# A change to a kernel

A Trainium2 kernel in raw Bass. Each change is traced through the code before it is run; then its result is given, and at the end why.

## The inputs

From the reference program:

~~~python
kernel_name = 'mk_conv_attn_hybrid_d2_conv_nhwc128_8b78d5'
~~~

The reference program's inputs, by name, type and shape:

~~~text
x: float32 [4, 32, 128, 128]
L0_conv_key_w: float32 [1, 16, 16, 9, 2]
L0_conv_key_skip_w: float32 [1, 16]
L0_conv_key_skip_b: float32 [16]
L0_conv_query_w: float32 [1, 16, 16, 9, 2]
L0_conv_query_skip_w: float32 [1, 16]
L0_conv_query_skip_b: float32 [16]
L0_conv_value_w: float32 [1, 16, 16, 9, 2]
L0_conv_value_skip_w: float32 [1, 16]
L0_conv_value_skip_b: float32 [16]
L0_conv_proj_w: float32 [16, 1, 32, 17, 2]
L0_conv_proj_skip_w: float32 [16, 1]
L0_conv_proj_skip_b: float32 [1]
L0_conv_norm1_g: float32 [1]
L0_conv_norm1_b: float32 [1]
L0_conv_attn_norm_g: float32 [1]
L0_conv_attn_norm_b: float32 [1]
L0_conv_norm2_g: float32 [1]
L0_conv_norm2_b: float32 [1]
L0_conv_mixer_w1: float32 [1, 1, 32, 17, 2]
L0_conv_mixer_skip_w1: float32 [1, 1]
L0_conv_mixer_skip_b1: float32 [1]
L0_conv_mixer_norm_g1: float32 [1]
L0_conv_mixer_norm_b1: float32 [1]
L0_conv_mixer_w2: float32 [1, 1, 32, 17, 2]
L0_conv_mixer_skip_w2: float32 [1, 1]
L0_conv_mixer_skip_b2: float32 [1]
L0_conv_mixer_norm_g2: float32 [1]
L0_conv_mixer_norm_b2: float32 [1]
L0_conv_mixer_out_g: float32 [1]
L0_conv_mixer_out_b: float32 [1]
L1_attn_rotation_params: float32 [16384]
L1_attn_entangle_params: float32 [16384]
L1_attn_Wq: float32 [128, 128]
L1_attn_Wk: float32 [128, 128]
L1_attn_Wv: float32 [128, 128]
L1_ffn_router_w: float32 [128, 8]
L1_ffn_router_b: float32 [8]
L1_ffn_expert_w: float32 [8, 128, 128]
L1_ffn_expert_b: float32 [8, 128]
~~~

## The kernel

This version passes the check below. Parts that the changes do not touch are left out, as marked.

~~~python
from contextlib import ExitStack
import numpy as np
import concourse.bass as bass
from concourse import mybir
F32 = mybir.dt.float32
F32R = mybir.dt.float32r
F16 = mybir.dt.float16
ALU = mybir.AluOpType
ACT = mybir.ActivationFunctionType
AX = mybir.AxisListType
P = 128
NB, NT, NH, NW = 4, 32, 128, 128
NI = NB * NT
HEADS = 16
# ... lines 15 to 17 left out
FM = 2 * K17
ROWS = 2 * K17
NM = ROWS * K17
MT = [(m, min(P, NM - m)) for m in range(0, NM, P)]
LOWT = 4
HC = 34
GRP = 4
# ... lines 25 to 29 left out
PIX = NH * NW
# ... lines 31 to 36 left out
EXPERTS = 8
SCALARS = ['L0_conv_norm1_g', 'L0_conv_norm1_b', 'L0_conv_attn_norm_g', 'L0_conv_attn_norm_b',
# ... lines 39 to 42 left out
def tables():
# ... lines 44 to 49 left out
    idft[:K17] = np.cos(2 * np.pi * k * n.T / P)
    idft[K17:FM] = np.sin(2 * np.pi * k * n.T / P)
    twice = np.where(np.arange(P) % K17 > 0, 2.0, 1.0)[:, None]
    batch = np.kron(np.eye(NB), np.ones((NT, NT))) / NT
    low = np.zeros((ROWS, K17))
    low[0:8, 1:9] = 2
# ... lines 56 to 63 stand in the diff
    var[:, 1:, 0, 0] = 0.5
    tie = np.arange(EXPERTS)[None, :] < np.arange(EXPERTS)[:, None]
    axis = np.full(P, P ** -0.5)
    axis[P - 1] -= 1.0
    house = np.eye(P) - 2.0 / (axis @ axis) * np.outer(axis, axis)
    house[:, P - 1] = 0.0
    pick = np.zeros((P, 2))
    pick[P - 1, 0] = 1.0
    def on_all(a):
        return np.broadcast_to(a.reshape(1, -1), (P, a.size))
    three = np.zeros((P, 3, P))
# ... lines 75 to 81 stand in the diff
        where[name] = (at, at + a.shape[1])
        at += a.shape[1]
    return np.concatenate([a for _, a in parts], 1).astype(np.float32), where
class Names(dict):
    def __getattr__(self, name):
# ... lines 87 to 92 left out
    def step(self, ins):
        ins.then_inc(self.sem, 1)
        self.n += 1
        self.eng.wait_ge(self.sem, self.off + self.n)
    def enter(self, it, per):
        self.before, self.per = self.n, per
# ... lines 99 to 103 left out
def reached(eng, sem, value):
    if not (isinstance(value, int) and value <= 0):
        eng.wait_ge(sem, value)
def over(ap, axis, n):
    shape = list(ap.shape)
    return ap.unsqueeze(axis).to_broadcast(shape[:axis] + [n] + shape[axis:])
def semaphores(nc, held, stage, names):
    made = {n: nc.alloc_semaphore(f"{stage}_{n}") for n in names.split()}
    held.extend(made.values())
    return Names(made)
def memory(nc, ctx, where):
    m = Views()
    def sb(scope, name, shape, dtype=F32):
        return scope.enter_context(nc.sbuf_tensor(name, shape, dtype))
# ... lines 118 to 120 left out
    m.ident = keep[:, 0:P]
    m.tie = keep[:, slice(*where['tie'])].rearrange("p (i j) -> p i j", i=EXPERTS)
    m.house = keep[:, slice(*where['house'])]
    m.pick = keep[:, slice(*where['pick'])]
# ... lines 125 to 128 left out
    m.col = small[:, 144:176]
    m.gram = small[:, 176:208]
    m.pair = [ctx.enter_context(nc.psum_tensor(f"banks_{i}", [P, 1024], F32))[:, :] for i in range(4)]
    m.ps = [m.pair[i // 2][:, i % 2 * 512:i % 2 * 512 + 512] for i in range(8)]
    shared = sb(ctx, "row_stats_and_image_stage", [P, 2 * GRP * NW])
    m.st = shared[:, 0:6 * NI].rearrange("p (t s) -> p t s", s=6)
    with ExitStack() as l0:
# ... lines 136 to 138 left out
        def tab(name, rows=P):
# ... lines 140 to 143 left out
        m.rows, m.cols, m.batch, m.low, m.var = tab('rows', FM), tab('cols', FM), tab('batch'), tab('low'), tab('var')
        pair = sb(l0, "pair", [P, 2, 2 * NM])
        m.wraw = pair[0:64, 0, :].rearrange("p (r k c) -> p r k c", r=ROWS, c=2)
        m.weff = pair[0:64, 1, :].rearrange("p (c m) -> p c m", c=2)
        m.feat = pair[:, 0, :].rearrange("p (x y) -> p x y", x=FM)
# ... lines 149 to 160 left out
        m.modes = sb(l0, "modes", [P, 2, NM])
        r = sb(l0, "transposed", [P, 1920])
        m.turned = r[:, :]
        m.modesT = r[:, 0:1280].rearrange("p (k c t) -> p k c t", k=5, c=2)
        m.wT = r[:, 1280:1920].rearrange("p (k c h) -> p k c h", k=5, c=2)
# ... lines 166 to 181 left out
    m.threes = m.coef.rearrange("p x y -> p (x y)")[:, 0:3 * P]
    m.three = m.threes.rearrange("p (j h) -> p j h", j=3)[0:3 * FM]
    m.square = m.a[:, :, :].rearrange("p a b -> p (a b)")[:, 0:FM * FM]
    m.spreadc, m.shift, m.row8 = m.turned[:, 1408:1536], m.turned[:, 1536:1664], m.turned[0:1, 1664:1792]
    m.slots = b[:, 8448:8448 + SLOTS * GRP * NW].rearrange("p (s t w) -> p s t w", s=SLOTS, t=GRP)
# ... lines 187 to 195 stand in the diff
                               for i in range(3))
    m.dcq = b[0:1, 12804:13316].rearrange("p (h s) -> p h s", h=HEADS)
    m.dck = b[0:1, 13316:15364].rearrange("p (h t) -> p h t", h=HEADS)
    m.wk = b[:, 15364:16384]
    m.zprod = [v.rearrange("p (k h t) -> p k h t", k=4, h=4)
# ... lines 201 to 212 left out
        m.wt = sb(l1, "weights", [P, 2, QW])
        m.wH = sb(l1, "weights_high", [P, DEEP, QW], F16)
        m.wL = sb(l1, "weights_low", [P, DEEP, QW], F16)
        m.oS = sb(l1, "sums", [P, QW])
# ... lines 217 to 235 left out
        m.both = sb(l1, "both_maps", [P, 3 * D])
# ... lines 237 to 251 left out
        m.pb = sb(l2, "scaled", [P, 3, 4, D])
        m.half = sb(l2, "scaled_halves", [P, 2, 2, D])
        m.one = sb(l2, "scaled_sum", [P, 2, D])
# ... lines 255 to 266 left out
def stage_tokens(nc, held, m, ins, const):
    s = semaphores(nc, held, "tokens", "dft tables x0 x1 x2 x3 weights cleared scalars v sums averaged added rooted split "
# ... lines 269 to 280 left out
    inside, mean, var, rstd, _ = m.norms
    wide = m.wide
    ready, shift = wide[:, 0:P], wide[:, P:2 * P]
    sq = wide[:, 0:2 * P].rearrange("p (g q e) -> p g q e", g=32, q=4)
    per = 6
    rounds = FQ // per
    chunks = [(0, 6), (6, 18), (18, 42), (42, 66)]
    with nc.Block() as block:
        @block.sync
        def _(sp):
            for g in range(NG):
                if g >= SLOTS:
                    sp.wait_ge(s.first, g - SLOTS + 1)
                sp.dma_start(m.slots[:, g % SLOTS], cols[:, g * GRP:g * GRP + GRP, :]).then_inc(slot[g % SLOTS], 16)
                if g in (3, 6, 9, 12):
                    q = g // 3 - 1
# ... lines 297 to 303 stand in the diff
            pool.tensor_copy(m.rowsH, m.three).then_inc(s.split, 1)
            pool.tensor_copy(m.colsH, m.cols).then_inc(s.split, 1)
            pool.wait_ge(s.split, 2)
            pool.tensor_tensor(m.rowsL, m.three, m.rowsH, ALU.subtract).then_inc(s.split, 1)
            pool.tensor_tensor(m.colsL, m.cols, m.colsH, ALU.subtract).then_inc(s.split, 1)
            pool.wait_ge(s.split, 4)
        @block.scalar
        def _(act):
            def scalar(i):
                src = ins[SCALARS[i]]
                if len(src.shape) == 2:
                    src = src.rearrange("a b -> (a b)")
                act.dma_start(m.sc[:, i:i + 1], src.partition_broadcast(P)).then_inc(s.scalars, 16)
            def conv(i):
# ... lines 318 to 320 left out
                if n == 'proj':
                    w = ins['L0_conv_proj_w'][:, 0]
                    act.dma_start(m.wraw[48:64, 0:16], w[:, 0:16]).then_inc(s.weights, 16)
                    act.dma_start(m.wraw[48:64, K17 + 1:ROWS], w[:, 31:15:-1]).then_inc(s.weights, 16)
# ... lines 325 to 328 left out
                act.dma_start(m.wraw[16 * i:16 * i + 16, 0:8, 0:9], w[:, 0:8]).then_inc(s.weights, 16)
                act.dma_start(m.wraw[16 * i:16 * i + 16, K17 + 1:K17 + 9, 0:9], w[:, 15:7:-1]).then_inc(s.weights, 16)
# ... lines 331 to 334 left out
            act.wait_ge(s.cleared, 1)
            with nc.allow_non_contiguous_dma(reason="skip weights and biases, a few numbers"):
                for g in range(NG):
                    act.wait_ge(s.first, g + 1)
                    act.copy(m.half33[:, g * GRP:g * GRP + GRP, :],
                             m.ps[g % 4][:, 0:GRP * FQ].rearrange("p (t x) -> p t x", t=GRP)).then_inc(s.copied, 1)
# ... lines 341 to 344 left out
                    if g == 28:
                        act.wait_ge(s.added, 1)
                        act.activation(rstd, var, ACT.Sqrt).then_inc(s.rooted, 1)
                    if g == 30:
                        act.wait_ge(s.added, 2)
                        act.activation(m.col[:, 4:5], m.col[:, 3:4], ACT.Sqrt).then_inc(s.rooted, 1)
# ... lines 351 to 359 left out
            act.wait_ge(s.weights, 16 * 8)
            act.wait_ge(s.scalars, 16 * (len(SCALARS) + 7))
        @block.tensor
        def _(pe):
            pe.wait_ge(s.dft, 16)
            for g in range(NG):
# ... lines 366 to 371 left out
                if g == 25:
                    pe.wait_ge(s.tables, 48)
                    pe.wait_ge(s.sums, 1)
                    pe.matmul(m.ps[4][:, 0:32], m.batch, total, start=True, stop=True).then_inc(s.averaged, 1)
                if g == 27:
                    pe.wait_ge(s.sums, 2)
                    pe.matmul(m.ps[5][:, 0:32], m.batch, var, start=True, stop=True).then_inc(s.averaged, 1)
            pe.wait_ge(s.spread, 1)
            pe.matmul(m.ps[6][:, 0:NB], ready, m.ident[:, 0:P:NT], start=True, stop=True)
            pe.matmul(m.ps[6][:, NB:2 * NB], shift, m.ident[:, 0:P:NT], start=True, stop=True).then_inc(s.picked, 1)
# ... lines 382 to 393 left out
        def _(vec):
# ... lines 395 to 401 left out
            vec.tensor_reduce(total, pairs[:, :, :, :, 1], AX.XY, ALU.add).then_inc(s.sums, 1)
# ... lines 403 to 412 left out
            vec.tensor_scalar(var, m.ps[5][:, 0:32], EPS, None, ALU.add).then_inc(s.added, 1)
# ... lines 414 to 416 left out
            vec.tensor_copy(shift.rearrange("p (g k) -> p g k", k=4), over(mean, 2, 4)).then_inc(s.spread, 1)
# ... lines 418 to 434 left out
            vec.wait_ge(s.copied, NG)
# ... lines 436 to 455 left out
def load_mixer(eng, m, ins, i, sem):
    w = ins[f'L0_conv_mixer_w{i}'][0, 0]
    eng.dma_start(m.mixw[:, 0:16], w[0:16].partition_broadcast(P)).then_inc(sem, 16)
    eng.dma_start(m.mixw[:, K17 + 1:ROWS], w[31:15:-1].partition_broadcast(P)).then_inc(sem, 16)
def form_modes(vec, c, feat, modes, k):
    f = feat.rearrange("p (a x) (b y) -> p a x b y", a=2, b=2)
    cc, cs, sc, ss = (f[:, a, 0:K17, b, 0:K17] for a in (0, 1) for b in (0, 1))
    re, im = (modes[:, i].rearrange("p (r k) -> p r k", r=ROWS) for i in (0, 1))
    vec.tensor_tensor(re[:, 0:K17], cc, ss, ALU.subtract)
    vec.tensor_tensor(re[:, K17:ROWS], cc, ss, ALU.add)
    vec.tensor_tensor(im[:, K17:ROWS], sc, cs, ALU.subtract)
    c.step(vec.scalar_tensor_tensor(out=im[:, 0:K17], in0=sc, scalar=-1.0, in1=cs, op0=ALU.mult, op1=ALU.subtract))
def stage_modes(nc, held, m):
    s = semaphores(nc, held, "modes", "v modes weights high turned copied gram")
    R2 = 2.0 ** 0.5
    wt = m.weff.rearrange("p c (r k) -> p c r k", r=ROWS)
# ... lines 472 to 479 stand in the diff
    with nc.Block() as block:
        @block.vector
        def _(vec):
            c = Chain(vec, s.v)
            wre, wim = wt[:, 0], wt[:, 1]
# ... lines 485 to 487 left out
            pi, ni = wim[0:48, 1:9, 0], wim[0:48, K17 + 1:K17 + 9, 0]
            even, odd = m.spare[0:48, 0:8], m.spare[0:48, 8:16]
            vec.tensor_tensor(even, pr, nr, ALU.add)
            c.step(vec.tensor_tensor(odd, pi, ni, ALU.subtract))
            vec.tensor_scalar(pr, even, 0.5, None, ALU.mult)
            vec.tensor_scalar(nr, even, 0.5, None, ALU.mult)
# ... lines 494 to 504 stand in the diff
            c.step(vec.tensor_scalar(h[:, :, 0:K33:32], f[:, :, 0:K33:32], by, R2, ALU.mult, ALU.mult))
            c.step(vec.tensor_scalar(h[:, 0, :], f[:, 0, :], by, R2, ALU.mult, ALU.mult))
            c.step(vec.tensor_scalar(h[:, 0, 0:K33:32], f[:, 0, 0:K33:32], by, None, ALU.mult))
            c.step(vec.memset(h[:, 32:66:33, :], 0.0))
            a1, a2, a3, a4 = (m.spare[:, 16 + 32 * i:48 + 32 * i] for i in range(4))
# ... lines 510 to 535 left out
        def _(pe):
            for i, bank in enumerate(banks):
                if i == 0:
                    pe.wait_ge(s.weights, 1)
                if bank[0][4] == 'modes':
                    pe.wait_ge(s.modes, 1)
# ... lines 542 to 544 left out
                mm.then_inc(s.turned, 1)
            pe.wait_ge(s.high, 1)
            for r, cs in enumerate(hbanks):
# ... lines 548 to 551 left out
                mm.then_inc(s.turned, 1)
            for k in range(HC):
                pe.wait_ge(s.copied, len(banks) + k // 4 + 1)
# ... lines 555 to 557 left out
        def _(act):
            for i, bank in enumerate(banks):
                act.wait_ge(s.turned, i + 1)
                for j, (_, n, dst, wide, _) in enumerate(bank):
                    ins = act.copy(dst, m.ps[i % NBK][0:n, j * P:j * P + wide])
                ins.then_inc(s.copied, 1)
            for r, cs in enumerate(hbanks):
                i = len(banks) + r
                act.wait_ge(s.turned, i + 1)
                act.copy(m.gramT[:, cs[0]:cs[-1] + 1, :].rearrange("p c t -> p (c t)"),
                         m.ps[i % NBK][:, 0:P * len(cs)]).then_inc(s.copied, 1)
def stage_weights(nc, held, m):
    s = semaphores(nc, held, "weights", "v")
    w = weight_views(m)
    with nc.Block() as block:
        @block.scalar
        def _(act):
            for g in range(16, 32):
                act.activation(m.a[:, :, g * 4:g * 4 + 4], m.a[:, :, g * 4:g * 4 + 4], ACT.Identity,
                               bias=m.back[:, g:g + 1], scale=m.rstd[:, g:g + 1])
        @block.vector
        def _(vec):
            c = Chain(vec, s.v)
# ... lines 581 to 599 stand in the diff
            vec.tensor_tensor(w.t3, pi, vi, ALU.mult)
            c.step(vec.tensor_tensor(w.t4, pr, pw, ALU.add))
            vec.tensor_tensor(w.t1, w.t1, w.t2, ALU.add)
            c.step(vec.tensor_tensor(w.t4, w.t4, vi, ALU.mult))
            vec.tensor_tensor(w.ur, w.t1, w.t3, ALU.subtract)
# ... lines 605 to 611 left out
            vec.tensor_scalar(w.cg, w.cg, 64.0, None, ALU.mult)
            c.step(vec.tensor_tensor(w.cm, sk[:, 32:48], sk[:, 48:64], ALU.mult))
            aq, ak = w.sum[0:1, 0, 0:16], w.sum[0:1, 0, 16:32]
            bq, bk = m.biases[0:1, 0:16], m.biases[0:1, 16:32]
            c.step(vec.scalar_tensor_tensor(out=w.r1[0:1], in0=aq, scalar=64.0, in1=bk, op0=ALU.mult, op1=ALU.mult))
# ... lines 617 to 623 stand in the diff
    w = Views()
    w.sum = m.wk[:, 0:240].rearrange("p (k h) -> p k h", k=5)
# ... lines 626 to 653 stand in the diff
            c.step(vec.tensor_tensor(m.score, m.ps[0][:, :].rearrange("p (h s) -> p h s", h=HEADS), m.score, ALU.add))
            c.step(vec.tensor_reduce(w.r1, m.score, AX.X, ALU.max))
            vec.tensor_tensor(m.score, m.score, over(w.r1, 2, NT), ALU.subtract).then_inc(s.sub, 1)
            vec.wait_ge(s.exp, 1)
# ... lines 658 to 729 stand in the diff
def stage_mix(nc, held, m, mix):
    s = semaphores(nc, held, "mix", "v mixed added stored xm odd used scaled summed free reduced turned copied low kept")
    w = weight_views(m)
    NCH = PIX // 512
    LOWS = [(0, 512), (512, 1024), (1024, FM * FM)]
    f0, f1 = (v.rearrange("p x y -> p (x y)") for v in (m.feat0, m.feat))
    steps = [(k, q) for k in range(len(MT)) for q in range(4)]
    a = m.a[:, :, :].rearrange("p a b -> p (a b)")
    with nc.Block() as block:
        @block.tensor
        def _(pe):
            for i, (lo, hi) in enumerate(LOWS):
                pe.matmul(m.ps[4 + i][:, 0:hi - lo], m.mixA, f0[:, lo:hi], start=True, stop=True).then_inc(s.low, 1)
            def spatial(n):
                reached(pe, s.added, n - 1)
                if n == 0:
                    pe.wait_ge(s.kept, len(LOWS))
                pe.matmul(m.ps[6 + n % 2], m.mixA, a[:, n * 512:n * 512 + 512], start=True, stop=True).then_inc(s.mixed, 1)
            for i, (k, q) in enumerate(steps):
                m0, n = MT[k]
                if i == 2:
                    pe.wait_ge(s.kept, len(LOWS))
# ... lines 752 to 759 stand in the diff
            for k, (m0, n) in enumerate(MT):
                pe.wait_ge(s.reduced, k + 1)
                if k == 0:
                    pe.wait_ge(s.used, len(steps))
                    pe.wait_ge(s.scaled, len(steps))
                reached(pe, s.copied, k - 2)
                for part in (0, 1):
                    mm = pe.transpose(m.ps[k % 3][:, part * P:part * P + n], m.modesT[0:n, k, part, :], m.ident[0:n, 0:n])
                mm.then_inc(s.turned, 1)
        @block.scalar
        def _(act):
            for i, (lo, hi) in enumerate(LOWS):
                act.wait_ge(s.low, i + 1)
                act.copy(f1[:, lo:hi], m.ps[4 + i][:, 0:hi - lo]).then_inc(s.kept, 1)
            for i, (k, q) in enumerate(steps):
                n = MT[k][1]
                act.wait_ge(s.odd, i + 1)
                reached(act, s.summed, i - 3)
                for h in range(4):
                    o = act.activation(m.zprod[i % 4][0:n, 3, h, :], m.ps[2 * (i % 3) + 1][0:n, h * P:h * P + P], ACT.Copy,
                                       scale=w.ur[0:n, k, 4 * q + h:4 * q + h + 1])
                o.then_inc(s.scaled, 1)
                for j in range(2 * i, min(2 * i + 2, NCH)):
                    act.wait_ge(s.mixed, j + 1)
                    act.copy(a[:, j * 512:j * 512 + 512], m.ps[6 + j % 2]).then_inc(s.added, 1)
            for k, (m0, n) in enumerate(MT):
                act.wait_ge(s.turned, k + 1)
                src = m.ps[k % 3][:, 0:2 * P].rearrange("p (c n) -> p c n", c=2)[:, :, 0:n]
                act.copy(m.modes[:, :, m0:m0 + n], src).then_inc(s.copied, 1)
        @block.sync
        def _(sp):
            for q in range(4):
                sp.wait_ge(s.added, NCH // 4 * (q + 1))
                sp.dma_start(mix[:, 32 * q:32 * q + 32, :], m.a[:, 32 * q:32 * q + 32, :]).then_inc(s.stored, 16)
            sp.wait_ge(s.stored, 64)
        @block.vector
        def _(vec):
            def reduce(k):
                n = MT[k][1]
                vec.wait_ge(s.summed, 4 * k + 4)
                for part in (0, 1):
                    e = vec.tensor_reduce(m.modesT[0:n, k, part, :], m.zsum[k % 2][0:n, part], AX.X, ALU.add)
                e.then_inc(s.reduced, 1)
            for i, (k, q) in enumerate(steps):
                n = MT[k][1]
                vec.wait_ge(s.xm, i + 1)
                reached(vec, s.summed, i - 3)
                for j, part, u in ((1, 1, w.ui), (0, 0, w.ur), (2, 0, w.ui)):
                    src = m.ps[2 * (i % 3) + part][0:n, :].rearrange("p (h t) -> p h t", h=4)
                    ins = vec.tensor_tensor(m.zprod[i % 4][0:n, j], src, over(u[0:n, k, 4 * q:4 * q + 4], 2, P), ALU.mult)
                    if j == 1:
                        ins.then_inc(s.odd, 1)
                ins.then_inc(s.used, 1)
                if k and q == 1:
                    reduce(k - 1)
            reduce(len(MT) - 1)
            vec.wait_ge(s.reduced, len(MT))
            vec.wait_ge(s.copied, len(MT))
            form_coefficients(vec, m, m.modes[:, 0], m.modes[:, 1])
        @block.gpsimd
        def _(pool):
            for i, (k, q) in enumerate(steps):
                n = MT[k][1]
                pool.wait_ge(s.used, i + 1)
                pool.wait_ge(s.scaled, i + 1)
                if q == 0:
                    reached(pool, s.reduced, k - 1)
                re, im = (m.zsum[k % 2][0:n, part, :, 4 * q:4 * q + 4].rearrange("p t h -> p h t") for part in (0, 1))
                z = m.zprod[i % 4]
                pool.tensor_tensor(re, z[0:n, 0], z[0:n, 1], ALU.subtract)
                pool.tensor_tensor(im, z[0:n, 2], z[0:n, 3], ALU.add).then_inc(s.summed, 1)
def form_coefficients(vec, m, re, im):
    g = m.coef.rearrange("p (a x) (b y) -> p a x b y", a=2, b=2)
    re, im = (v.rearrange("p (r k) -> p r k", r=ROWS) for v in (re, im))
# ... lines 834 to 837 left out
    return vec.scalar_tensor_tensor(out=g[:, 0, :, 1], in0=ip, scalar=-1.0, in1=im_, op0=ALU.mult, op1=ALU.subtract)
# ... lines 839 to 856 left out
def stage_inverse(nc, held, m, kind, mix=None, ins=None):
    s = semaphores(nc, held, "inverse_" + kind, "in0 in1 in2 in3 v sized rooted total scaled turned high low first bhigh "
# ... lines 859 to 870 left out
    def first_mixer(pool):
        scratch = m.ft.rearrange("p x y -> p (x y)")
        zr, zi, t1, t2, wide = (scratch[:, NM * k:NM * k + (NM if k < 4 else 2 * NM)] for k in range(5))
        half = scratch[:, 0:FM * FM].rearrange("p (x y) -> p x y", x=FM)
# ... lines 875 to 880 left out
        pool.memset(m.mixw, 0.0).then_inc(s.cleared, 1)
# ... lines 882 to 888 left out
        re, im = (m.modes[:, i].rearrange("p (r k) -> p r k", r=ROWS) for i in (0, 1))
# ... lines 890 to 894 left out
        pool.wait_ge(s.weights, 32)
# ... lines 896 to 903 left out
        pool.wait_ge(s.turned, len(COEF_BANKS))
# ... lines 905 to 913 left out
    with nc.Block() as block:
        @block.sync
        def _(sp):
            if kind == 'proj':
                mix_img = mix.rearrange("t h w -> h t w")
                for q in range(QUADS):
                    if q >= 4:
                        sp.wait_ge(s.used, 3 * (q - 3))
                    t = slice(12 * q, min(NI, 12 * q + 12))
                    sp.dma_start(m.b[:, t, :], mix_img[:, t, :]).then_inc(arrived[q % 4], 16)
                    if q == 3:
                        sp.wait_ge(s.cleared, 1)
                        load_mixer(sp, m, ins, 1, s.weights)
            if kind == 'mix1':
# ... lines 928 to 934 left out
                sp.wait_ge(s.weights, 32)
        @block.gpsimd
        def _(pool):
            if kind == 'proj':
                first_mixer(pool)
            if kind == 'mix1':
                for b in range(len(sets)):
# ... lines 942 to 946 left out
                    pool.wait_ge(s.ready, b + 1)
# ... lines 948 to 953 left out
        def _(pe):
            def first(q):
# ... lines 956 to 960 left out
                for i, g in enumerate(range(4 * q, min(4 * q + 4, TRIPLES))):
                    n = min(3, NI - 3 * g)
                    part = m.ps[q % 2][0:n * FM, i * NW:i * NW + NW]
# ... lines 964 to 968 left out
            def second(b):
# ... lines 970 to 972 left out
                if b >= 4:
                    pe.wait_ge(s.used, b - 3)
                out = m.ps[2 + b % 4][:, 0:len(gs) * NW]
                part = slice(0, len(gs) * NW)
                pe.matmul(out, m.rowsH[:, j, :], m.halfH[:, q % 2, part], start=True, stop=False)
                pe.matmul(out, m.rowsL[:, j, :], m.halfH[:, q % 2, part], start=False, stop=False)
                pe.matmul(out, m.rowsH[:, j, :], m.halfL[:, q % 2, part], start=False, stop=True).then_inc(s.rows, 1)
            def forward(b):
                pe.wait_ge(s.ready, b + 1)
                if b >= 2:
                    pe.wait_ge(s.copied, b - 1)
# ... lines 984 to 987 left out
            if kind == 'proj':
                pe.wait_ge(s.sized, 1)
                pe.matmul(m.ps[0][:, 0:1], m.unity, m.col[:, 24:25], start=True, stop=True).then_inc(s.total, 1)
# ... lines 991 to 1010 left out
        def _(act):
            def half(q):
# ... lines 1013 to 1020 left out
            def copied(b):
# ... lines 1022 to 1037 left out
            for r, xs in enumerate(COEF_BANKS):
# ... lines 1039 to 1041 left out
                src = m.ps[2 + r % 6][0:FM, 0:n * P].rearrange("p (x t) -> p x t", x=n)
# ... lines 1043 to 1068 left out
        def _(vec):
            c = Chain(vec, s.v)
            def half(q):
# ... lines 1072 to 1126 left out
            for r, xs in enumerate(COEF_BANKS):
# ... lines 1128 to 1130 left out
                src = m.ps[2 + r % 6][0:FM, 0:n * P].rearrange("p (x t) -> p x t", x=n)
# ... lines 1132 to 1147 left out
def stage_factors(nc, held, m):
    s = semaphores(nc, held, "factors", "v ones sums summed added rooted row column scale")
    half = m.spare[:, 128:2176]
    ones, total, mean, var = m.spare[:, 0:P], half[:, 0:128], half[:, 128:256], half[:, 256:384]
    root, root2, t = half[:, 384:512], half[:, 512:640], half[:, 640:768]
    dev = half[:, 768:1024].rearrange("p (t k) -> p t k", k=2)
    bi2, prod = half[:, 1024:1152], m.spare[:, 2432:2432 + FM * FM]
# ... lines 1155 to 1229 left out
def stage_mixer(nc, held, m):
    s = semaphores(nc, held, "mixer", "v ones second sums summed added rooted spread rows")
    rounds = [(0, 12), (12, 24), (24, 34)]
    zr, zi, t1, t2 = (m.spare[:, NM * k:NM * k + NM] for k in range(4))
    wide, prod = m.spare[:, 4 * NM:4 * NM + FM * FM], m.spare[:, 0:FM * FM]
    ones = m.unity
    total, mean, t, var = (m.coef.rearrange("p x y -> p (x y)")[:, P * i:P * i + P] for i in range(4))
# ... lines 1237 to 1339 left out
    c.step(vec.scalar_tensor_tensor(out=dev, in0=q, scalar=1.0 / D, in1=dev, op0=ALU.mult, op1=ALU.add))
# ... lines 1341 to 1343 left out
def stage_maps(nc, held, m, ins):
# ... lines 1345 to 1347 left out
    raw, rawT, both, housed, housedT = m.raw, m.rawT, m.both, m.housed, m.housedT
    size, root, fs = m.size, m.root, m.fs
    with nc.Block() as block:
        @block.sync
        def _(sp):
            for i, n in enumerate(names):
                src = ins[n]
                if len(src.shape) == 1:
                    src = src.rearrange("(d e) -> d e", d=D)
# ... lines 1357 to 1387 left out
        def _(vec):
# ... lines 1389 to 1408 left out
            for i in range(3):
                part = housed[:, i * D:i * D + D]
# ... lines 1411 to 1436 left out
QW = 1024
QN = SEQ // QW
# ... lines 1439 to 1469 left out
def stage_attention(nc, held, m):
# ... lines 1471 to 1473 left out
    full, free, row = [s.full0, s.full1], [s.free0, s.free1], [s.row0, s.row1]
    use = side_uses()
# ... lines 1476 to 1479 left out
        bank, _, freed, n = side(key)
# ... lines 1481 to 1484 left out
        bank, filled, _, n = side(key)
# ... lines 1486 to 1489 left out
    with nc.Block() as block:
        @block.tensor
        def _(pe):
            def scores(t):
# ... lines 1494 to 1502 left out
                part = slice(k * P, k * P + P)
# ... lines 1504 to 1522 left out
            def turn(n, low):
# ... lines 1524 to 1527 left out
                src = m.vL if low else m.vH
# ... lines 1529 to 1546 left out
            def query(c, h):
                pe.wait_ge(s.turned, 4 * c + 4)
                bank = begin(pe, ('query', c, h))
                part = slice(c % QN * QW + 512 * h, c % QN * QW + 512 * h + 512)
# ... lines 1551 to 1554 left out
            def result(c, j):
                pe.wait_ge(s.split, 2 * c + 1 + (j > 0))
                bank = begin(pe, ('result', c, j))
                for i, n in enumerate(tiles(j)):
                    part = slice(n * P, n * P + P)
# ... lines 1560 to 1634 left out
        def _(vec):
            def turned(n, low, i):
# ... lines 1637 to 1666 left out
            def query_low(c, h):
                bank = side(('query', c, h))[0]
                q, part = c % 2, slice(512 * h, 512 * h + 512)
# ... lines 1670 to 1768 left out
        def _(pool):
            done = 0
# ... lines 1771 to 1792 left out
            def split(c, i):
                h, part = i // 2, slice(i // 2 * 512, i // 2 * 512 + 512)
# ... lines 1795 to 1828 left out
BATCHES = [3, 5, 8, 8, 8]
# ... lines 1830 to 1835 left out
        at, slots = first[k - 1] * GRP, BATCHES[k - 1] * GRP
# ... lines 1837 to 1844 left out
def stage_ffn(nc, held, m, ins, out):
# ... lines 1846 to 1860 left out
    with nc.Block() as block:
# ... lines 1862 to 1877 left out
        def _(pe):
# ... lines 1879 to 1884 left out
            def logit(t):
# ... lines 1886 to 1890 left out
                for j in range(GRP):
                    at = ((t - first[k]) * GRP + j) * 2 * EXPERTS
                    part, cols = m.ps[6][:, at:at + 2 * EXPERTS], slice(EXPERTS * D, EXPERTS * D + 2 * EXPERTS)
# ... lines 1894 to 1932 left out
        def _(act):
            def normed(t, tiles):
# ... lines 1935 to 1937 left out
                for j in tiles:
                    img = t * GRP + j
                    e = act.activation(m.ln[:, t % 4, j, 0:D - 1], m.b[:, img, 0:D - 1], ACT.Identity,
                                       scale=m.fac[:, 1, img:img + 1], bias=m.fac[:, 2, img:img + 1])
# ... lines 1942 to 1948 left out
            def exps_of(k):
                act.wait_ge(s.shifted, k + 1)
                part = m.ex[:, 0:BATCHES[k] * GRP, :]
                act.activation(part, part, ACT.Exp).then_inc(s.exp, 1)
            def scaled(n):
# ... lines 1954 to 1957 left out
                for e in range(4):
                    o = act.activation(m.pb[:, n % 3, e, :], m.ps[ABANK[n % 2]][:, e * D:e * D + D], ACT.Copy,
                                       scale=m.gate[:, n, 4 + e:5 + e])
# ... lines 1961 to 2104 left out
def build(nc, ins, const, where, out, upto=99):
    with ExitStack() as ctx:
        mix = nc.dram_tensor("mixed_scratch", (NI, NH, NW), F32, kind="Internal").ap()
        m = memory(nc, ctx, where)
        held = []
# ... lines 2110 to 2136 left out
def kernel(**inputs):
# ... lines 2138 to 2140 left out
    arrays, ins = {}, {}
    for name in NAMES:
        a = np.ascontiguousarray(inputs[name])
        arrays[f"in_{name}"] = a
        ins[name] = nc.dram_tensor(f"in_{name}", a.shape, mybir.dt.from_np(a.dtype), kind="ExternalInput").ap()
# ... lines 2146 to 2152 left out
~~~

## The check

Each version is built for the chip and then run in the instruction-level simulator with its race detector on. The run must end, and the outputs must be finite and agree with the reference within bounds. A version can fail by a data race, a semaphore race, a deadlock, NaN or inf, wrong values, a read of memory that it has not written, or a refusal by the build. The simulator fills memory that was never written with NaN and refuses most reads of bytes that still belong to an earlier tile.

## Change 1, to the kernel above

~~~diff
--- before.py
+++ after.py
@@ -56,8 +56,11 @@
     low[K17 + 1:K17 + 9, 1:9] = 2
     low[1:9, 0] = 2
     low[0, 0] = 1
-    lowm = np.zeros(P * len(MT))
-    lowm[:NM] = 64 * low.ravel()
+    few = np.zeros((P, 2))
+    for j, (re, im) in enumerate(((1, 0), (0, 1), (1, 0), (0, -1))):
+        for i in range(9):
+            few[9 * j + i] = 64 * low[i, 0] * re, 64 * low[i, 0] * im
+    assert low.sum() == 2 * 136 + 1 and (low[0:8, 1:9] == 2).all() and (low[18:26, 1:9] == 2).all()
     var = np.zeros((2, K17, 2, K17))
     var[:, 1:, :, 1:] = 1
     var[0, 0, :, 1:] = 2
@@ -75,7 +78,7 @@
     for j in range(3):
         three[FM * j:FM * j + FM, j] = idft[:FM]
     parts = [('ident', np.eye(P)), ('tie', on_all(tie)), ('house', house), ('pick', pick), ('dft', dft), ('rows', idft), ('cols', idft * twice),
-             ('batch', batch), ('low', lowm.reshape(len(MT), P).T), ('var', on_all(var)),
+             ('batch', batch), ('low', few), ('var', on_all(var)),
              ('three', three.reshape(P, 3 * P))]
     at, where = 0, {}
     for name, a in parts:
@@ -187,9 +190,18 @@
     m.wide = m.mixw.rearrange("p r k c -> p (r k c)")[:, 0:2 * P]
     m.prod = b[:, 0:8192].rearrange("p (k h t) -> p k h t", k=4, h=HEADS)
     m.hg = b[:, 8448:8448 + FQ * FQ]
-    m.probT = b[:, 8448:10496].rearrange("p (h t) -> p h t", h=HEADS)
-    m.probD = b[:, 0:2048].rearrange("p (h t) -> p h t", h=HEADS)
-    m.mixD = b[:, 2048:2176]
+    m.few = b[:, 8448:10496].rearrange("p (h t) -> p h t", h=HEADS)
+    m.probT = b[:, 8448:8960].rearrange("p (h t) -> p h t", h=HEADS)
+    few = m.feat.rearrange("p x y -> p (x y)")
+    m.fewW = few[0:64, 256:328].rearrange("p (c j i) -> p c j i", c=2, j=4)
+    m.fewX = few[:, 328:400].rearrange("p (s j i) -> p s j i", s=2, j=4)
+    m.wq = few[:, 0:256].rearrange("p (u c h) -> p u c h", u=2, c=2)
+    m.qk = few[:, 400:464].rearrange("p (u h) -> p u h", u=2)
+    m.pq = few[:, 464:592].rearrange("p (i u h) -> p i u h", i=4, u=2)
+    m.aA = few[:, 592:640].rearrange("p (i h) -> p i h", i=3)
+    m.aS = few[:, 640:656]
+    m.lowW = b[0:64, 0:256].rearrange("p (c m) -> p c m", c=2)
+    m.lowX = b[:, 256:512].rearrange("p (c m) -> p c m", c=2)
     m.mixT = b[:, 2176:2304]
     m.mixA = m.turned[:, 1280:1408]
     m.score, m.expo, m.prob = (b[:, 10496 + 512 * i:11008 + 512 * i].rearrange("p (h s) -> p h s", h=HEADS)
@@ -297,7 +309,7 @@
                     sp.dma_start(m.a[:, q * Q:q * Q + Q, :], x[:, q * Q:q * Q + Q, :]).then_inc(arrived[q], 16)
         @block.gpsimd
         def _(pool):
-            pool.memset(m.wraw, 0.0).then_inc(s.cleared, 1)
+            pool.memset(m.feat, 0.0).then_inc(s.cleared, 1)
             pool.memset(m.turned, 0.0)
             pool.memset(m.unity, 1.0)
             pool.wait_ge(s.tables, 48)
@@ -472,8 +484,10 @@
     jobs = []
     for k, (m0, n) in enumerate(MT):
         jobs += [(m.weff[:, cpt, m0:m0 + n], n, m.wT[0:n, k, cpt, :], 64, 'weights') for cpt in (0, 1)]
-    for k, (m0, n) in enumerate(MT):
-        jobs += [(m.modes[:, cpt, m0:m0 + n], n, m.modesT[0:n, k, cpt, :], P, 'modes') for cpt in (0, 1)]
+    jobs += [(m.lowW[:, cpt], P, m.wq[:, 0, cpt, :], 64, 'weights') for cpt in (0, 1)]
+    jobs += [(m.fewW[:, cpt].rearrange("p j i -> p (j i)"), 36, m.wq[0:36, 1, cpt, :], 64, 'weights') for cpt in (0, 1)]
+    jobs += [(m.lowX[:, cpt], P, m.modesT[:, 0, cpt, :], P, 'modes') for cpt in (0, 1)]
+    jobs += [(m.fewX[:, cpt].rearrange("p j i -> p (j i)"), 36, m.modesT[0:36, 1, cpt, :], P, 'modes') for cpt in (0, 1)]
     banks = [jobs[i:i + 2] for i in range(0, len(jobs), 2)]
     hbanks = [list(range(i, min(HC, i + 4))) for i in range(0, HC, 4)]
     NBK = 6
@@ -494,11 +508,27 @@
             vec.tensor_scalar(pi, odd, 0.5, None, ALU.mult)
             vec.tensor_scalar(ni, odd, -0.5, None, ALU.mult)
             c.step(vec.memset(wim[0:48, 0:1, 0], 0.0))
+            for cpt, half in ((0, wre), (1, wim)):
+                vec.tensor_copy(m.fewW[:, cpt], over(half[:, 0:9, 0], 1, 4))
+                pick = m.lowW[:, cpt].rearrange("p (a r k) -> p a r k", a=2, r=8)
+                vec.tensor_copy(pick[:, 0], half[:, 0:8, 1:9])
+                vec.tensor_copy(pick[:, 1], half[:, 18:26, 1:9])
             vec.drain().then_inc(s.weights, 1)
             form_modes(vec, c, m.ft, m.modes, K33)
             flat = m.modes.rearrange("p c m -> p (c m)")
             c.step(vec.tensor_scalar(flat, flat, m.col[:, 0:1], None, ALU.mult))
             c.step(vec.tensor_tensor(m.modes[:, 0, 0:1], m.modes[:, 0, 0:1], m.col[:, 1:2], ALU.add))
+            x0, x1 = (m.modes[:, part].rearrange("p (r k) -> p r k", r=ROWS)[:, 0:9, 0] for part in (0, 1))
+            for part in (0, 1):
+                v = m.modes[:, part].rearrange("p (r k) -> p r k", r=ROWS)
+                pick = m.lowX[:, part].rearrange("p (a r k) -> p a r k", a=2, r=8)
+                vec.tensor_copy(pick[:, 0], v[:, 0:8, 1:9])
+                vec.tensor_copy(pick[:, 1], v[:, 18:26, 1:9])
+            vec.tensor_copy(m.fewX[:, 0, 0], x0)
+            vec.tensor_copy(m.fewX[:, 0, 1:3], over(x1, 1, 2))
+            vec.tensor_copy(m.fewX[:, 0, 3], x0)
+            vec.tensor_copy(m.fewX[:, 1, 0:2], over(x0, 1, 2))
+            vec.tensor_copy(m.fewX[:, 1, 2:4], over(x1, 1, 2))
             vec.drain().then_inc(s.modes, 1)
             h, f, by = m.hg.rearrange("p (x y) -> p x y", x=FQ), m.ft, m.col[:, 0:1]
             c.step(vec.tensor_scalar(m.hg, m.ft.rearrange("p x y -> p (x y)"), by, 2.0, ALU.mult, ALU.mult))
@@ -581,19 +611,23 @@
             sk = m.skips
             n5 = len(MT)
             c.step(vec.tensor_tensor(w.sum, m.wT[:, :, 0, 0:48], over(sk[:, 0:48], 1, n5), ALU.add))
-            qr, kr, vr = w.sum[:, :, 0:16], w.sum[:, :, 16:32], w.sum[:, :, 32:48]
-            qi, ki, vi, pi = (m.wT[:, :, 1, 16 * i:16 * i + 16] for i in range(4))
+            vr = w.sum[:, :, 32:48]
+            vi, pi = (m.wT[:, :, 1, 16 * i:16 * i + 16] for i in (2, 3))
             v0, pr = m.wT[:, :, 0, 32:48], m.wT[:, :, 0, 48:64]
-            low = over(m.low, 2, HEADS)
-            vec.tensor_tensor(w.t1, qr, kr, ALU.mult)
-            vec.tensor_tensor(w.t2, qi, ki, ALU.mult)
-            vec.tensor_tensor(w.t3, qi, kr, ALU.mult)
-            c.step(vec.tensor_tensor(w.t4, qr, ki, ALU.mult))
-            vec.tensor_tensor(w.t1, w.t1, w.t2, ALU.add)
-            c.step(vec.tensor_tensor(w.t3, w.t3, w.t4, ALU.subtract))
-            vec.tensor_tensor(w.ar, w.t1, low, ALU.mult)
-            c.step(vec.tensor_tensor(w.ai, w.t3, low, ALU.mult))
-            c.step(vec.tensor_scalar(w.an, w.ai, -1.0, None, ALU.mult))
+            c.step(vec.tensor_tensor(m.qk, m.wq[:, :, 0, 0:32], over(sk[:, 0:32], 1, 2), ALU.add))
+            q0, k0, q1, k1 = m.qk[:, :, 0:16], m.qk[:, :, 16:32], m.wq[:, :, 1, 0:16], m.wq[:, :, 1, 16:32]
+            vec.tensor_tensor(m.pq[:, 0], q0, k0, ALU.mult)
+            vec.tensor_tensor(m.pq[:, 1], q1, k1, ALU.mult)
+            vec.tensor_tensor(m.pq[:, 2], q1, k0, ALU.mult)
+            c.step(vec.tensor_tensor(m.pq[:, 3], q0, k1, ALU.mult))
+            vec.tensor_tensor(m.pq[:, 0], m.pq[:, 0], m.pq[:, 1], ALU.add)
+            c.step(vec.tensor_tensor(m.pq[:, 2], m.pq[:, 2], m.pq[:, 3], ALU.subtract))
+            vec.tensor_scalar(m.aA[:, 0, :], m.pq[:, 0, 0], 128.0, None, ALU.mult)
+            vec.tensor_scalar(m.aA[:, 1, :], m.pq[:, 2, 0], 128.0, None, ALU.mult)
+            vec.tensor_scalar(m.aA[:, 2, :], m.pq[:, 2, 0], -128.0, None, ALU.mult)
+            c.step(vec.tensor_scalar(m.aS, m.pq[:, 0, 1], m.low[:, 0:1], None, ALU.mult))
+            c.step(vec.scalar_tensor_tensor(out=m.aS, in0=m.pq[:, 2, 1], scalar=m.low[:, 1:2], in1=m.aS,
+                                            op0=ALU.mult, op1=ALU.add))
             pw = over(sk[:, 48:64], 1, n5)
             vec.tensor_tensor(w.t1, v0, pw, ALU.mult)
             vec.tensor_tensor(w.t2, pr, vr, ALU.mult)
@@ -617,7 +651,7 @@
             c.step(vec.scalar_tensor_tensor(out=w.r2[0:1], in0=ak, scalar=64.0, in1=bq, op0=ALU.mult, op1=ALU.mult))
             c.step(vec.scalar_tensor_tensor(out=w.r3[0:1], in0=bq, scalar=64.0, in1=bk, op0=ALU.mult, op1=ALU.mult))
             vec.tensor_copy(m.dcq, over(w.r1[0:1], 2, NT))
-            c.step(vec.tensor_tensor(m.dck, over(m.modesT[0:1, 0, 0, :], 1, HEADS), over(w.r2[0:1], 2, P), ALU.mult))
+            c.step(vec.tensor_tensor(m.dck, over(m.modesT[0:1, 1, 1, :], 1, HEADS), over(w.r2[0:1], 2, P), ALU.mult))
             c.step(vec.tensor_tensor(m.dck, m.dck, over(w.r3[0:1], 2, P), ALU.add))
             c.step(vec.memset(w.one[0:1], 1.0))
 def weight_views(m):
@@ -626,28 +660,24 @@
     big = [m.wk[:, 240 + 80 * i:320 + 80 * i].rearrange("p (k h) -> p k h", k=5) for i in range(9)]
     w.ar, w.ai, w.an, w.ur, w.ui, w.t1, w.t2, w.t3, w.t4 = big
     w.cg, w.cm = m.wk[:, 960:976], m.wk[:, 976:992]
-    w.r1, w.mix = m.wk[:, 640:656], m.wk[:, 656:688]
+    w.r1, w.mix, w.mixT = m.wk[:, 640:656], m.wk[:, 656:688], m.wk[:, 688:720]
     w.r2, w.r3, w.one = m.wk[:, 720:736], m.wk[:, 800:816], m.wk[:, 880:912]
     return w
 def stage_scores(nc, held, m):
-    s = semaphores(nc, held, "scores", "v a p0 p1 p2 p3 used done sub exp cleared probs turned copied mixed mixc")
+    s = semaphores(nc, held, "scores", "v p0 p1 p2 p3 p4 done sub exp cleared mixed mixc")
     w = weight_views(m)
-    ready = [s.p0, s.p1, s.p2, s.p3]
-    left = [(w.ar, 0), (w.ai, 1), (w.ar, 1), (w.an, 0)]
+    ready = [s.p0, s.p1, s.p2, s.p3, s.p4]
+    left = [(0, 0), (1, 1), (0, 1), (2, 0)]
     with nc.Block() as block:
-        def operands(k, j):
-            a, part = left[j]
-            return over(m.modesT[:, k, part, :], 1, HEADS), over(a[:, k, :], 2, P)
+        def operands(j):
+            i, part = left[j]
+            return over(m.modesT[:, 0, part, :], 1, HEADS), over(m.aA[:, i, :], 2, P)
         @block.vector
         def _(vec):
             c = Chain(vec, s.v)
-            for k in range(LOWT):
-                for j in (0, 1):
-                    if k:
-                        vec.wait_ge(s.used, 4 * (k - 1) + j + 1)
-                    x, a = operands(k, j)
-                    vec.tensor_tensor(m.prod[:, j], x, a, ALU.mult).then_inc(ready[j], 1)
-            sh = [HEADS, NT]
+            for j in (0, 1):
+                x, a = operands(j)
+                vec.tensor_tensor(m.prod[:, j], x, a, ALU.mult).then_inc(ready[j], 1)
             gram = over(m.gram, 1, HEADS)
             c.step(vec.tensor_tensor(m.score, gram, over(w.cg, 2, NT), ALU.mult))
             vec.wait_ge(s.done, 1)
@@ -658,72 +688,52 @@
             c.step(vec.tensor_reduce(w.r1, m.expo, AX.X, ALU.add))
             c.step(vec.reciprocal(w.r1, w.r1))
             c.step(vec.tensor_tensor(m.prob, m.expo, over(w.r1, 2, NT), ALU.mult))
-            vec.wait_ge(s.cleared, 2)
+            vec.transpose(m.probT.rearrange("p h t -> p (h t)"), m.prob.rearrange("p h s -> p (h s)"))
+            c.step(vec.tensor_tensor(m.score, m.prob, over(w.cm, 2, NT), ALU.mult))
+            c.step(vec.tensor_reduce(w.mix, m.score.rearrange("p h s -> p s h"), AX.X, ALU.add))
+            c.step(vec.transpose(w.mixT, w.mix))
+            vec.wait_ge(s.cleared, 1)
             for b in range(NB):
                 q = slice(NT * b, NT * b + NT)
-                ins = vec.tensor_copy(m.probD[q, :, NT * b:NT * b + NT], m.prob[q])
-            ins.then_inc(s.probs, 1)
-            c.step(vec.tensor_tensor(m.score, m.prob, over(w.cm, 2, NT), ALU.mult))
-            c.step(vec.tensor_reduce(w.mix, m.score.rearrange("p h s -> p s h"), AX.X, ALU.add))
-            for b in range(NB):
-                q = slice(NT * b, NT * b + NT)
-                ins = vec.tensor_copy(m.mixD[q, NT * b:NT * b + NT], w.mix[q])
-            ins.then_inc(s.probs, 1)
-            vec.wait_ge(s.mixed, 1)
-            c.step(vec.tensor_copy(m.mixT, m.ps[5][:, 0:P]))
-            vec.scalar_tensor_tensor(out=m.mixA, in0=m.ps[5][:, 0:P], scalar=m.col[:, 0:1], in1=m.ident,
+                ins = vec.tensor_copy(m.mixT[q, NT * b:NT * b + NT], w.mixT[q])
+            c.step(ins)
+            vec.scalar_tensor_tensor(out=m.mixA, in0=m.mixT, scalar=m.col[:, 0:1], in1=m.ident,
                                      op0=ALU.mult, op1=ALU.add)
             vec.tensor_scalar(m.row8, m.unity[0:1, :], m.col[0:1, 8:9], None, ALU.mult)
             vec.tensor_scalar(m.spreadc, m.unity, m.col[:, 1:2], None, ALU.mult).then_inc(s.mixc, 1)
-            vec.wait_ge(s.mixed, 2)
+            vec.wait_ge(s.mixed, 1)
             c.step(vec.tensor_copy(m.shift, m.ps[6][:, 0:P]))
         @block.gpsimd
         def _(pool):
-            for k in range(LOWT):
-                if k:
-                    pool.wait_ge(s.used, 4 * (k - 1) + 3)
-                x, a = operands(k, 2)
-                pool.tensor_tensor(m.prod[:, 2], x, a, ALU.mult).then_inc(ready[2], 1)
+            x, a = operands(2)
+            pool.tensor_tensor(m.prod[:, 2], x, a, ALU.mult).then_inc(ready[2], 1)
+            pool.tensor_tensor(m.few[0:36], over(m.modesT[0:36, 1, 0, :], 1, HEADS), over(m.aS[0:36], 2, P), ALU.mult)\
+                .then_inc(ready[4], 1)
             pool.wait_ge(s.done, 1)
-            pool.memset(m.probD, 0.0).then_inc(s.cleared, 1)
-            pool.memset(m.mixD, 0.0).then_inc(s.cleared, 1)
+            pool.memset(m.mixT, 0.0).then_inc(s.cleared, 1)
         @block.scalar
         def _(act):
-            for k in range(LOWT):
-                if k:
-                    act.wait_ge(s.used, 4 * (k - 1) + 4)
-                a, part = left[3]
-                for h in range(HEADS):
-                    ins = act.activation(m.prod[:, 3, h, :], m.modesT[:, k, part, :], ACT.Copy, scale=a[:, k, h:h + 1])
-                ins.then_inc(ready[3], 1)
+            for h in range(HEADS):
+                ins = act.activation(m.prod[:, 3, h, :], m.modesT[:, 0, 0, :], ACT.Copy, scale=m.aA[:, 2, h:h + 1])
+            ins.then_inc(ready[3], 1)
+            act.activation(m.col[:, 14:15], m.col[:, 0:1], ACT.Exp)
             act.wait_ge(s.sub, 1)
             act.activation(m.expo, m.score, ACT.Exp).then_inc(s.exp, 1)
-            for i in range(4):
-                act.wait_ge(s.turned, i + 1)
-                act.copy(m.probT[:, 4 * i:4 * i + 4, :].rearrange("p h t -> p (h t)"), m.ps[1 + i][:, :])\
-                    .then_inc(s.copied, 1)
         @block.tensor
         def _(pe):
-            for k in range(LOWT):
-                for j in range(4):
-                    pe.wait_ge(ready[j], k + 1)
-                    for b in range(NB):
-                        q = slice(NT * b, NT * b + NT)
-                        mm = pe.matmul(m.ps[0][q, :], m.modesT[:, k, j // 2, q], m.prod[:, j, :, q],
-                                       start=(k == 0 and j == 0), stop=False)
-                    mm.then_inc(s.used, 1)
+            for i, j in enumerate((0, 2, 3, 1, 4)):
+                pe.wait_ge(ready[j], 1)
+                for b in range(NB):
+                    q = slice(NT * b, NT * b + NT)
+                    if j == 4:
+                        pe.matmul(m.ps[0][q, :], m.modesT[0:36, 1, 1, q], m.few[0:36, :, q], start=False, stop=False)
+                    else:
+                        pe.matmul(m.ps[0][q, :], m.modesT[:, 0, j // 2, q], m.prod[:, j, :, q], start=(i == 0), stop=False)
             for b in range(NB):
                 q = slice(NT * b, NT * b + NT)
-                pe.matmul(m.ps[0][q, :], m.modesT[0:1, 0, 0, q], m.dcq, start=False, stop=False)
+                pe.matmul(m.ps[0][q, :], m.modesT[0:1, 1, 1, q], m.dcq, start=False, stop=False)
                 mm = pe.matmul(m.ps[0][q, :], w.one[0:1], m.dck[:, :, q], start=False, stop=True)
             mm.then_inc(s.done, 1)
-            pe.wait_ge(s.probs, 1)
-            for h in range(HEADS):
-                mm = pe.transpose(m.ps[1 + h // 4][:, (h % 4) * P:(h % 4) * P + P], m.probD[:, h, :], m.ident)
-                if h % 4 == 3:
-                    mm.then_inc(s.turned, 1)
-            pe.wait_ge(s.probs, 2)
-            pe.transpose(m.ps[5][:, 0:P], m.mixD, m.ident).then_inc(s.mixed, 1)
             pe.wait_ge(s.mixc, 1)
             pe.matmul(m.ps[6][:, 0:P], m.spreadc, m.mixT, start=True, stop=False)
             pe.matmul(m.ps[6][:, 0:P], m.unity[0:1, :], m.row8, start=False, stop=True).then_inc(s.mixed, 1)
@@ -752,8 +762,11 @@
                 reached(pe, s.used, i - 2)
                 reached(pe, s.scaled, i - 2)
                 for part in (0, 1):
-                    mm = pe.matmul(m.ps[2 * (i % 3) + part][0:n, :], m.modes[:, part, m0:m0 + n],
-                                   m.probT[:, 4 * q:4 * q + 4, :], start=True, stop=True)
+                    o = m.ps[2 * (i % 3) + part][0:n, :].rearrange("p (h b t) -> p h b t", h=4, b=NB)
+                    for b in range(NB):
+                        rows = slice(NT * b, NT * b + NT)
+                        mm = pe.matmul(o[:, :, b, :], m.modes[rows, part, m0:m0 + n], m.probT[rows, 4 * q:4 * q + 4, :],
+                                       start=True, stop=True)
                 mm.then_inc(s.xm, 1)
                 for j in range(2 * i, min(2 * i + 2, NCH)):
                     spatial(j)
~~~

### Trace

1. Hunks in order.
- Tables: `low` becomes [128, 2], built in `few`.
- Memory: `m.few` is b 8448:10496 and `m.probT` shrinks to b 8448:8960. Small views lie in `m.feat`, with `lowW`/`lowX` in b 0:512. `probD` and `mixD` go.
- Tokens: the clearing memset covers `m.feat` instead of `m.wraw`.
- Modes: transposes of low and few selections replace those of all modes, and vector copies feed them.
- Weights: `qk`, `pq`, `aA`, `aS` replace `ar`, `ai`, `an`.
- Views: `w.mixT` is added at wk 688:720.
- Scores: one k trip plus a 36-row term. Vector transposes replace PE transposes. Semaphores `a`, `used`, `probs`, `turned`, `copied` go; `p4` arrives.
- Mix: one K=128 matmul becomes four K=32 matmuls into column blocks of one bank.

2. Tables. Is the assert met? K17 is 17, since `form_modes` with K17 blocks matches FM=34. `low[0:8,1:9]` gives 128, `low[18:26,1:9]` 128, `low[1:9,0]` 16 and `low[0,0]` 1. The sum is 273 = 2·136+1. The main 128 modes have weight 64·2 = 128, matching the constants on `aA`. Rows 0..35 of `few` carry the column k=0.

3. Space in `feat`. NM = 34·17 = 578, so `pair[:,0,:]` holds 1156 floats. `wq` takes 0:256, `fewW` 256:328, `fewX` 328:400, `qk` 400:464, `pq` 464:592, `aA` 592:640, `aS` 640:656. They are disjoint and inside.
`wraw` shares partitions 0:64. Is it still wanted when `fewW` is written? The lines forming `weff` are left out. The printed vector work already updates `weff` in place before `fewW`, and no printed line reads `wraw` afterwards. `wq` is written by scalar only after `s.weights`, PE and `s.turned`.

4. Unwritten bytes. `wq[:, 1]` receives only rows 0:36, yet `m.qk` and `m.pq` read all 128. `pool.memset(m.feat, 0.0)` wrote every row first; rows 36:64 may retain finite DMA data. Only `aS[0:36]` feeds the score. The weight DMAs follow `act.wait_ge(s.cleared, 1)`, so the larger memset precedes them.

5. `lowW` and `lowX` in b 0:512. Could `m.ft` lie there and still be needed? In the proj stage `first_mixer` uses `m.ft` while sync fills all of `m.b`, so `ft` is elsewhere. `hg` starts at 8448. If `gramT`, whose place is left out, overlaps b 0:512, scalar writes it only after `s.turned` passes every earlier bank, which is after the PE has read `lowX`.

6. Transpose jobs. There are 10 + 2 + 2 + 2 + 2 = 18 jobs and 9 pairs. Pairs 0..6 are weights; pairs 7 and 8 have tag 'modes' and wait for `s.modes`. `lowW` [64,128] gives [128,64], `fewW` [64,36] gives [36,64], and `fewX` [128,36] gives [36,128]. All match `n` and `wide`. Later counts use `len(banks)`, so they move together. Both drains follow the new copies: `weights` after `fewW`/`lowW`, and `modes` after `fewX`/`lowX`. Their sources end with `c.step`.

7. Algebra of the few term. Rows j=0..3: moving part 0 is x0,x1,x1,x0 and stationary part 1 is x0,x0,x1,x1. With coefficients ar, ai, ar, −ai this gives x0·ar·x0 + x0·ai·x1 + x1·ar·x1 − x1·ai·x0, the same four products as `left`. For the low part, j//2 selects stationary x0,x0,x1,x1 against x0·a0, x1·a1, x0... 
Correction: `left[2] = (0, 1)` and `left[3] = (2, 0)`, so the moving operands are x0·ar, x1·ai, x1·ar, −x0·ai. This agrees. DC moves to `modesT[0:1, 1, 1, :]`, whose row 0 is `x0[0]`, as `dck` and `dcq` need.

8. Weights chain. `m.pq[:, 3]` is stepped before the sums, `pq[:, 2]` before `aA`, and `aS` before its in-place update. The shapes [P,2,16] and [P,16] agree. `w.sum` remains for the DC terms, and `w.ur`, `w.ui` are still formed.

9. Scores semaphores. `p0`..`p4` each get one increment and one PE wait. PE takes products 0, 2, 3, 1, 4; `start` is set only at i=0, once per quadrant. The Trainium skill says groups in different quadrants of a bank are independent. The K=36 term, K=1 terms and final `stop` follow on PE, then `done`. No wait on a deleted semaphore is left; `cleared` and `mixed` each reach 1 and are waited for at 1. No cycle appears.

10. Overlaps in scores. `few` and `probT` share b 8448:8960. Pool writes `few`, PE reads it before `done`, and vector writes `probT` after `vec.wait_ge(s.done, 1)`. `mixT` lies in `prod`; pool clears it after `done`, and vector waits for `cleared` before the four block copies. `w.mixT` lies in the dead `t1`, beside `r1` 640:656 and `mix` 656:688. `score`, `expo`, `prob` begin at 10496, above `few`.

11. Vector transpose. The Trainium skill states that VectorE transposes independent 32×32 blocks. `prob` [128,16·32] has one such block per batch and head, so `probT[s, h, t]` comes out with key on the partition. `w.mixT` likewise. `prob` and `w.mix` are stepped before. `probT` is read in the next block. The new Exp on `m.col[:, 14:15]` reads column 0, which no printed line writes in this block; other uses of column 14 may be in omitted lines.

12. Mix matmuls. For i=0, part=0, the four b use rows 0:32, 32:64, 64:96, 96:128 and output [128,4,32], a strided quarter of `ps[0]`. The last k has n=66. Moving `probT[rows, 4q:4q+4]` is [32,4,32]; the shapes match and 4·32 columns per b make up 512. Each start=True clears bits only, never data, and nothing accumulates afterwards, so the earlier quarters survive. `xm` is on the final matmul, and the `used`/`scaled` waits still guard bank reuse. Off-diagonal batches were zero before, so the values agree.

13. Do the four row tiles collide? They write one bank and the same quadrants with no wait between them. The Trainium skill warns that TensorE writes from different row tiles into one bank × quadrant may run together and raise a collision on silicon. The byte ranges are disjoint and one engine issues them, with MATMULs completing in program order. So a detector ordering by bytes and engine queue sees nothing; one modelling row tiles would report a bank conflict. This stays open and is the principal risk.

14. Weighing. Layout, algebra, semaphores and first writes all hold. The only fault that could be met is the row-tile bank conflict of step 13, possible rather than certain under the simulator. The riskiest new overlap, `probT` over `few`, is closed by `vec.wait_ge(s.done, 1)`. The forecast is a pass, with a bank conflict as the chief alternative.

Verdict before the run: it passes the check (chance of passing: 64 in 100).

### Result

The version failed with a data race.

~~~text
PsumBankConflict: PSUM bank conflict (core 0): PE WRITE(banks_0) and the earlier PE WRITE(banks_0) both use PSUM bank 0, partitions 0-31, and nothing orders them: the earlier instruction is PE instruction #318 and engine PE is only synchronized with PE instructions through #314. PSUM collision: two Tensor Engine matmuls from different row tiles (stationary operands at SBUF partitions 0 and 32, tiling mode 32x128) write the same PSUM bank quadrant (partitions 0-127 and 0-127) without ordering. The PE array runs different row tiles of one tiling mode concurrently; on trn2 this is NRT error 1004 (PSUM_COLLISION) at 4 or more fp32 columns per matmul and silently wrong sums at 1-2 columns.
Prior Instruction I-1280 :  PE Matmult out=[dt.float32@banks_0_set:[[1024, 128], [128, 4], [1, 32]]] in=[dt.float32@images_b_set+8448:[[16384, 32], [1, 128]], dt.float32@modes_set:[[1156, 32], [1, 128]]] start_tensor_calc=True stop_tensor_calc=True tile_size=(32, 128) tile_position=(0, 0) 
Current Instruction I-1281 :  PE Matmult out=[dt.float32@banks_0_set+32:[[1024, 128], [128, 4], [1, 32]]] in=[dt.float32@images_b_set+532736:[[16384, 32], [1, 128]], dt.float32@modes_set+36992:[[1156, 32], [1, 128]]] start_tensor_calc=True stop_tensor_calc=True tile_size=(32, 128) tile_position=(32, 0) 
~~~

## Trying a fix

Step 13 found this fault: I-1280 and I-1281 are `b` = 0 and 1 of the first mix step, row tiles at partitions 0 and 32, both in bank 0. A repair that keeps these row tiles in one bank needs a wait or an explicit drain between row tiles, because queue order does not suffice.

~~~diff
--- before.py
+++ after.py
@@ -739,5 +739,5 @@
             pe.matmul(m.ps[6][:, 0:P], m.unity[0:1, :], m.row8, start=False, stop=True).then_inc(s.mixed, 1)
 def stage_mix(nc, held, m, mix):
-    s = semaphores(nc, held, "mix", "v mixed added stored xm odd used scaled summed free reduced turned copied low kept")
+    s = semaphores(nc, held, "mix", "v mixed added stored xm odd used scaled summed free reduced turned copied low kept tiled")
     w = weight_views(m)
     NCH = PIX // 512
@@ -762,8 +762,11 @@
                 reached(pe, s.used, i - 2)
                 reached(pe, s.scaled, i - 2)
-                for part in (0, 1):
-                    o = m.ps[2 * (i % 3) + part][0:n, :].rearrange("p (h b t) -> p h b t", h=4, b=NB)
-                    for b in range(NB):
-                        rows = slice(NT * b, NT * b + NT)
+                for b in range(NB):
+                    if b:
+                        mm.then_inc(s.tiled, 1)
+                        pe.wait_ge(s.tiled, (NB - 1) * i + b)
+                    rows = slice(NT * b, NT * b + NT)
+                    for part in (0, 1):
+                        o = m.ps[2 * (i % 3) + part][0:n, :].rearrange("p (h b t) -> p h b t", h=4, b=NB)
                         mm = pe.matmul(o[:, :, b, :], m.modes[rows, part, m0:m0 + n], m.probT[rows, 4 * q:4 * q + 4, :],
                                        start=True, stop=True)
~~~

Each row tile now writes its two banks, then the part 1 matmul raises `tiled`, and the next tile waits for it. The counts run 3i+1 to 3i+3, so all 20 steps end at 60 and no increment outruns its wait. The final matmul still raises `xm`, and `used` and `scaled` still guard bank reuse. One more semaphore is needed. The remaining risk is a wrong value or a later fault that the conflict hid. Chance of passing: 86 in 100.

The patched version passed the check.

The pass confirms that waits between row tiles remove the conflict, with the four-way split, the batch slices and the column layout kept. That cures the fault. It gives up the overlap of the row tiles of a part, and it also holds part 0 of the next tile behind part 1 of the previous one, though these use different banks. A wait is not the only possible repair: row tiles that write different banks need none between them. The pass rests on the simulator; the patched version was not run on a chip.

## Why change 1 failed

The deciding rule stands in the message and on the Trainium skill's PSUM page: writes from different row tiles of one tiling mode into one bank × quadrant need synchronization, even at different bytes. The fault is real on a chip: each matmul writes 4·32 = 128 columns per partition, and both sources give error 1004 from 4 columns up. Before change 1, a single K=128 matmul per part used all 128 rows of the array, so no second row tile existed.

The trace in hindsight. Step 13 went wrong in its weighing. It found the row tiles and cited the rule, then left open whether the simulator's detector models them, and let a detector "ordering by bytes and engine queue" count towards a pass. The rule goes by bank × quadrant, so "The byte ranges are disjoint" protects nothing. Completion in program order does not either: the Trainium skill's TensorE page shows matmuls of different row tiles starting about 4 ns apart, so they overlap. The row starts 0, 32, 64, 96 and the single `m.ps[2 * (i % 3) + part]` for all b were printed; they were enough to call the breach certain at the first trip.

Step 12 shares the fault: "the earlier quarters survive" follows from the `start=True` flags alone and ignores concurrent writes. Step 14 then called a rule broken on the first trip "possible rather than certain". The patched version keeps the layout of step 12 and adds the missing order.

To carry over. When matmuls of one tiling mode contract over SBUF partitions that fall in different row tiles, whether or not they were split from one matmul, check that no two of these row tiles write the same PSUM bank and quadrant without a wait or an explicit drain between them. Disjoint columns and PE queue order do not make it safe.
